# A change to a kernel

A Trainium2 kernel in raw Bass. Each change is traced through the code before it is run; then its result is given, and at the end why.

## The inputs

The reference program's inputs, by name, type and shape:

~~~text
L0_attn_x: float32 [16, 256, 128]
L0_attn_W: float32 [128, 384]
L0_ffn_router_w: float32 [8, 128]
L0_ffn_rg: float32 [8, 128, 512]
L0_ffn_ru: float32 [8, 128, 512]
L0_ffn_rd: float32 [8, 512, 128]
L0_ffn_sg: float32 [128, 1024]
L0_ffn_su: float32 [128, 1024]
L0_ffn_sd: float32 [1024, 128]
L1_attn_in_proj_weight: float32 [384, 128]
L1_attn_in_proj_bias: float32 [384]
L1_attn_out_proj_weight: float32 [128, 128]
L1_attn_out_proj_bias: float32 [128]
L1_ffn_w_red: float32 [128, 16]
L1_ffn_wg: float32 [8, 16]
L1_ffn_w1: float32 [8, 128, 512]
L1_ffn_b1: float32 [8, 512]
L1_ffn_w2: float32 [8, 512, 128]
L1_ffn_b2: float32 [8, 128]
~~~

## The kernel

This version passes the check below. Parts that the changes do not touch are left out, as marked.

~~~python
from contextlib import ExitStack
import numpy as np
import concourse.bass as bass
import concourse.mybir as mybir
F32 = mybir.dt.float32
BF16 = mybir.dt.bfloat16
I32 = mybir.dt.int32
U32 = mybir.dt.uint32
ALU = mybir.AluOpType
ACT = mybir.ActivationFunctionType
AX = mybir.AxisListType.X
P = 128
BATCH, SEQ, D = 16, 256, 128
T = BATCH * SEQ
NT = T // P
QT = SEQ // P
LN_EPS = 1e-5
NEG = -9e15
E0, I0, IS0 = 8, 512, 1024
CAP = 5 * T // 4 // E0
CT = CAP // P
SLOTS = E0 * CAP
HALF = CAP // 2
# ... lines 24 to 29 stand in the diff
MAX_BIAS = 8.0
PARTS = 3
TILE = 32
HG = P // TILE
KROWS = PARTS * PARTS * HD
LIN = KROWS
MROW = LIN + 2 * PARTS
KALL = MROW + PARTS
# ... lines 38 to 43 stand in the diff
E1, I1, GD = 8, 512, 16
TILES = NT + E1 - 1
ROW = D + 4
XR = 8
PART_TILES = 4
STATS_PARTS = NT // PART_TILES
ID_ROW = D + 1
NO_TOKEN = 1 << 20
W_ALL = 2 * I1 + I1 // P + D
EXP_LAG = 25
# ... lines 54 to 59 stand in the diff
TURN_OUT, COPY_OUT, OUT = BACK + 7, BACK + 9, BACK + 12
RESIDUAL, RESIDUAL_STATS, RESIDUAL_VARIANCE, ROOT_5 = BACK + 13, BACK + 14, BACK + 15, BACK + 16
NORM_5_0, NORM_5_1, TURN_5, COPY_5, ROUTER_5, LOGITS_5 = BACK + 18, BACK + 24, BACK + 27, BACK + 28, BACK + 31, BACK + 32
# ... lines 63 to 66 left out
QUADS = NT // QUAD
def bf16_parts(value):
    parts, rest = [], np.float32(value)
    for _ in range(PARTS):
# ... lines 71 to 94 left out
def alive(b, n):
    return not isinstance(b, int) or 0 <= b < n
def pipelined(eng, step, n, lag, peel=2, places=2, ahead=0):
    for b in range(peel):
        step(b, b % places)
    with eng.Fori(peel // places, (n - ahead) // places) as i:
        for k in range(places):
            step(places * i + k, k)
    for b in range(n - ahead, n + lag):
        step(b, b % places)
# ... lines 105 to 108 left out
def _build(nc, t, ctx):
# ... lines 110 to 113 left out
    bank = [ctx.enter_context(nc.psum_tensor(f"bank{n}", [P, 512], F32)) for n in range(8)]
    xw = sb("xw", [P, NT, ROW])
# ... lines 116 to 149 left out
    half = sb("half", [P, E1])
    tile_no = sb("tile_no", [P, TILES, E1])
    empty_row = sb("empty_row", [P, ROW])
    slot5 = sb("slot5", [P, NT, 1], U32)
    lg5 = sb("lg5", [P, NT, E1])
# ... lines 155 to 163 left out
    slope_row = sb("slope_row", [1, PARTS * NH])
    slope_col = sb("slope_col", [PARTS * NH, 1])
    ARENA = 36900
    arena = sb("arena", [P, ARENA])
    used = [0]
    def carve(shape, dt=F32):
        n = int(np.prod(shape[1:])) * (2 if dt == BF16 else 4) // 4
        a = arena[:, used[0]:used[0] + n]
        used[0] += n
        assert used[0] <= ARENA, used
        if dt != F32:
            a = a.bitcast(dt)
        if len(shape) > 2:
            names = "abcde"[:len(shape) - 1]
            a = a.rearrange(f"p ({' '.join(names)}) -> p {' '.join(names)}",
                            **{n: m for n, m in zip(names[1:], shape[2:])})
        return a
    hidden = carve([P, 2, IS0 // P, GT * P])
    after_hidden, used[0] = used[0], 0
# ... lines 183 to 196 left out
    rinv = carve([P, 2, QT])
    probsT = carve([P, QT, SEQ])
# ... lines 199 to 210 stand in the diff
    xg = carve([P, 2, CT, ID_ROW])
    xgT = carve([P, 2, CAP])
    eo = carve([P, 2, CT, D])
    r_rms = carve([P, NT])
    rk = [carve([P, NT, 2]) for _ in range(4)]
    send_rows = carve([P, 4, 2, ID_ROW])
    send_slot = sb("send_slot", [P, 4, 2], U32)
    after_routed = used[0]
# ... lines 219 to 224 stand in the diff
    norm3 = carve([P, 2, QT, 2])
    h3 = carve([P, 2, QT, D])
# ... lines 227 to 247 stand in the diff
    q_row = carve([P, SEQ], BF16)
    k_row = carve([P, SEQ], BF16)
    one_row = carve([P, SEQ], BF16)
    slope_rows = carve([P, SEQ], BF16)
    used[0] = after_routed
# ... lines 253 to 255 left out
    used[0] = 0
# ... lines 257 to 307 left out
    sent = [sem(f"sent{k}") for k in range(4)]
    gu_mm = sem("gu_mm")
    sil_done = sem("sil_done")
    hid_done = sem("hid_done")
    down_mm = sem("down_mm")
    down_read = sem("down_read")
# ... lines 314 to 323 left out
    back_rows_done = sem("back_rows_done")
# ... lines 325 to 341 left out
    qk3_in = [sem(f"qk3_in{k}") for k in range(RING)]
# ... lines 343 to 345 left out
    rows_set = sem("rows_set")
    factor_set = sem("factor_set")
    factored = sem("factored")
    rows_in = sem("rows_in")
# ... lines 350 to 403 left out
    part_dram = nc.dram_tensor("qk_parts", (2, 2, PARTS, P, SEQ), BF16).ap()
    def wait_apart(eng, *waits):
        for s, v in waits:
            eng.wait_ge(s, v)
            eng.sem_inc(waits_met, 1)
# ... lines 409 to 414 left out
    def _(sp):
        sp.dma_start(wqkv[:], t["L0_attn_W"]).then_inc(w_in, 16)
        for c in range(XC):
            n = NT // XC
            sp.dma_start(x[:, n * c:n * c + n, :], x_dram[:, n * c:n * c + n, :]).then_inc(x_in[c], 16)
        for dst, src in ((w3[:], t["w3"]), (w_out[:], t["w_out"]), (bqk[:], t["bqk"]),
                         (bv[:], t["bv"]), (bo[:], t["bo"].partition_broadcast(P))):
            sp.dma_start(dst, src).then_inc(w3_in, 16)
        sp.dma_start(w_router, t["L0_ffn_router_w"]).then_inc(w_shared_in, 16)
        sp.dma_start(w_sg, t["L0_ffn_sg"]).then_inc(w_shared_in, 16)
        sp.dma_start(w_su, t["L0_ffn_su"]).then_inc(w_shared_in, 16)
        sp.dma_start(w_sd, t["L0_ffn_sd"].rearrange("(c p) d -> p c d", p=P)).then_inc(w_shared_in, 16)
        for dst, src in ((w_redT[:], t["w_redT"]), (wgT[:], t["wgT"]), (wg_all[:], t["wg"].partition_broadcast(P))):
            sp.dma_start(dst, src).then_inc(w3_in, 16)
# ... lines 429 to 434 left out
                     empty_row[:].unsqueeze(1).to_broadcast([P, E1 * T // P, ROW])).then_inc(tables_in, 16)
        sp.wait_ge(slope_set, 2)
# ... lines 437 to 443 stand in the diff
        def load_expert(e, p):
            if alive(e, E0):
                if alive(e - 2, E0):
                    sp.wait_ge(xg_tr, e - 1)
                    sp.wait_ge(back_rows_done, e - 1)
# ... lines 449 to 452 left out
        load_weights(1, 1)
        for k in range(4):
# ... lines 455 to 471 stand in the diff
            if c >= 5:
# ... lines 473 to 495 stand in the diff
        sp.wait_ge(tables_in, 16)
        for n, (name, width) in enumerate((("w1", I1), ("w2", I1), ("b1", I1 // P))):
            at = (0, I1, 2 * I1)[n]
            sp.dma_start(w_all[:, :, at:at + width], t[name]).then_inc(tables_in, 16)
# ... lines 500 to 506 left out
        sp.wait_ge(sent5, 16 * NT)
        pipelined(sp, sorted_rows, TILES, 0, XR, XR, XR - 1)
# ... lines 509 to 511 left out
    def _(pool):
# ... lines 513 to 520 left out
        def rsqrt(n):
            lo = PART_TILES * (n % STATS_PARTS)
            r4 = rstd[:, lo:lo + PART_TILES]
            pool.wait_ge(var_done, n + 1)
            nc.gpsimd.tensor_scalar(r4, mean_var[:, lo:lo + PART_TILES, 1], LN_EPS, None, ALU.add).then_inc(eps_done, 1)
# ... lines 526 to 532 left out
        nc.gpsimd.iota(iota_e[:], pattern=[[0, NT], [1, E0]], base=0, channel_multiplier=0,
                       allow_small_or_imprecise_dtypes=True)
        nc.gpsimd.iota(back_id[:], pattern=[[2 * P, NT], [1, 2]], base=0, channel_multiplier=2,
                       allow_small_or_imprecise_dtypes=True)
        nc.gpsimd.iota(spare_slot[:], pattern=[[2 * P, NT], [1, 2]], base=SLOTS, channel_multiplier=2,
# ... lines 538 to 545 left out
        nc.gpsimd.memset(half[:], 0.5)
# ... lines 547 to 570 left out
        nc.gpsimd.tensor_tensor(inv_norm[:], inv_norm[:], half[:], ALU.pow).then_inc(norm_root, 1)
        def send(i):
            for k in range(4):
                if not isinstance(i, int):
                    pool.wait_ge(sent[k], 32 * i)
# ... lines 576 to 579 left out
            for k in range(4):
                for j in range(2):
                    nc.gpsimd.indirect_dma_start(out=xg_dram, out_offset=bass.IndirectOffsetOnAxis(ap=send_slot[:, k, j:j + 1], axis=0),
                                                 in_=send_rows[:, k, j, :], in_offset=None).then_inc(sent[k], 16)
# ... lines 584 to 586 left out
        with pool.Fori(1, NT // 4) as i:
# ... lines 588 to 593 left out
        def bias_strips():
            pool.wait_ge(slope_in, 16)
            strip(nc.gpsimd.iota(rel, pattern=[[1, SEQ + P]], base=-P, channel_multiplier=-1, allow_small_or_imprecise_dtypes=True))
            for h in range(FULL):
# ... lines 598 to 600 left out
                if n == PARTS:
# ... lines 602 to 604 left out
            for h in range(FULL, CLAMPED):
                f = factor[:, h - FULL, :]
                strip(nc.gpsimd.tensor_scalar(f, rel[:, P:P + SEQ], -SLOPES[h], MAX_BIAS, ALU.mult, ALU.add))
                strip(nc.gpsimd.tensor_scalar(f, f, 0.0, None, ALU.min))
            n = PARTS * NH
            strip(nc.gpsimd.memset(one_row[0:n], 1.0))
            strip(nc.gpsimd.iota(rel[0:n, 0:SEQ], pattern=[[1, SEQ]], base=0, channel_multiplier=0, allow_small_or_imprecise_dtypes=True))
            strip(nc.gpsimd.tensor_copy(q_row[0:n], rel[0:n, 0:SEQ]))
# ... lines 613 to 624 stand in the diff
                                             oob_is_err=False).then_inc(eo_out[p], 16)
        places(0)
# ... lines 627 to 632 left out
        def root(mean_var, shift, scale, done):
            nc.gpsimd.tensor_scalar(scale, mean_var[:, :, 1], LN_EPS, None, ALU.add).then_inc(root_step, 1)
# ... lines 635 to 654 left out
        def output_bias(c):
            pool.wait_ge(h3_done, c + 1)
            xs = x[:, QT * c:QT * c + QT, :]
            nc.gpsimd.tensor_tensor(xs, xs, bo[:].unsqueeze(1).to_broadcast([P, QT, D]), ALU.add).then_inc(bo_done, 1)
        def root5(e):
            pool.wait_ge(var5_done, e + 1)
            root(mv5[:, e % 2], xw[:, QT * e:QT * e + QT, D + 2], xw[:, QT * e:QT * e + QT, D + 3], rstd5_done)
        def apply_factor(n):
# ... lines 663 to 666 left out
            for k in range(QT):
                first = capped_from(h, k)
                if first < SEQ:
                    pr = prT3[:, n % PR, k, first:SEQ]
                    last = nc.gpsimd.tensor_tensor(pr, pr, factor[:, h - FULL, first - P * k:SEQ - P * k], ALU.mult)
# ... lines 672 to 680 left out
        def add5(q):
            found = picked_b[:, QUAD * q:QUAD * q + QUAD]
            pool.wait_ge(quad5, 2 * q + 1)
            nc.gpsimd.tensor_tensor(quad_sum[:, 0:2], found[:, 0:2], found[:, 2:4], ALU.add).then_inc(root_step, 1)
            pool.wait_ge(root_step, root_steps[0] + 1)
            nc.gpsimd.tensor_tensor(quad_sum[:, 2], quad_sum[:, 0], quad_sum[:, 1], ALU.add).then_inc(root_step, 1)
            root_steps[0] += 2
            pool.wait_ge(root_step, root_steps[0])
            nc.gpsimd.tensor_tensor(before_b[:], before_b[:], quad_sum[:, 2], ALU.add).then_inc(quad5, 1)
        for slot3 in range(FIRST_SLOT, LAST_SLOT):
# ... lines 691 to 713 left out
    def hidden_e(p):
        return hidden[:, p].rearrange("p c t -> p (c t)")[:, 0:I0 // P * CAP].rearrange("p (c t) -> p c t", t=CAP)
# ... lines 716 to 718 left out
    def _(dve):
        def link(ins):
            chain[0] += 1
            ins.then_inc(dve_chain, 1)
            dve.wait_ge(dve_chain, chain[0])
        def part_stats(k):
            dve.wait_ge(x_in[k * PART_TILES // (NT // XC)], 16)
# ... lines 726 to 735 left out
        def step(b, p):
# ... lines 737 to 746 left out
            if alive(c, BATCH):
# ... lines 748 to 751 left out
                for u in range(QT):
                    nc.vector.scalar_tensor_tensor(out=x[:, 2 * c + u, :], in0=bank[6 + q][:, P * u:P * u + P],
                                                   scalar=rinv[:, q, u:u + 1], in1=x[:, 2 * c + u, :],
                                                   op0=ALU.mult, op1=ALU.add).then_inc(att_done, 1)
# ... lines 756 to 765 left out
            if alive(c, BATCH):
# ... lines 767 to 776 left out
                for u in range(QT):
                    first = P * u
# ... lines 779 to 801 left out
        nc.vector.tensor_scalar(r_rms, ln_tmp[:], RMS_EPS, None, ALU.add).then_inc(ms_done, 1)
        def highest(values, best, lo=0, n=NT):
# ... lines 804 to 807 left out
        def first_of(index, onehot, lo=0, n=NT):
# ... lines 809 to 825 left out
        nc.vector.tensor_reduce(inv_norm[:], wg_all[:], AX, ALU.add).then_inc(sq_done, 1)
        logits, rest, rank = rt[0], rt[1], rt[2]
        weight, mine, fits, goes = rk
        def route_logits():
            dve.wait_ge(router_mm, NG)
# ... lines 831 to 841 left out
        def route_second():
            first_of(rs[2], oh[:, 1])
            nc.vector.tensor_tensor(rs[4], rs[3], rs[1], ALU.subtract).then_inc(d12_done, 1)
            nc.vector.tensor_tensor(picked_b, oh[:, 0], oh[:, 1], ALU.add).then_inc(picked, 1)
        def route_weights():
            dve.wait_ge(e2_done, 1)
            link(nc.vector.tensor_scalar(rs[6], rs[5], 1.0, None, ALU.add))
# ... lines 849 to 851 left out
        def route_rank(k):
            link(nc.vector.tensor_tensor(rt[3], oh[:, k], rank, ALU.mult))
            link(nc.vector.tensor_reduce(mine[:, :, k], rt[3], AX, ALU.add))
        def route_slots():
            link(nc.vector.tensor_scalar(fits, mine, float(CAP), None, ALU.is_lt))
            for k in range(2):
                last = nc.vector.scalar_tensor_tensor(out=goes[:, :, k], in0=rs[2 * k], scalar=float(CAP), in1=mine[:, :, k],
                                                      op0=ALU.mult, op1=ALU.add)
# ... lines 860 to 862 left out
            link(nc.vector.tensor_tensor(goes, goes, spare_slot[:], ALU.add))
# ... lines 864 to 895 left out
        def product(n, k, out, free):
            dve.wait_ge(sil_done, n + 1)
            if free is not None:
                dve.wait_ge(down_mm, free)
# ... lines 900 to 924 stand in the diff
                    nc.vector.tensor_copy(eo[:, p, 4, :], bank[7][:, 0:P]).then_inc(down_read, 1)
# ... lines 926 to 935 stand in the diff
            for u in range(QT):
                last = nc.vector.scalar_tensor_tensor(out=x[:, 2 * c + u, :], in0=given[:, p, 2 * u + k, :],
                                                      scalar=gate_w[:, 2 * c + u, k:k + 1], in1=x[:, 2 * c + u, :],
                                                      op0=ALU.mult, op1=ALU.add)
# ... lines 940 to 953 left out
        def row_max(n):
# ... lines 955 to 962 left out
            for u in range(QT):
                last = nc.vector.tensor_tensor_reduce(biased[n % 2 * QT + u], bank[n % 2][:, SEQ * u:SEQ * u + SEQ],
                                                      alibi[:, h, P * (1 - u):P * (1 - u) + SEQ], -1.0, BIG,
                                                      ALU.add, ALU.min, nmax3[:, c % 2, u, h:h + 1])
# ... lines 967 to 978 left out
        def divide(e, u):
            sums = bank[5][:].rearrange("p (n d) -> p n d", d=TILE)
            dve.wait_ge(ob_tr, QT * e + u + 1)
            nc.vector.reciprocal(rinv3[:, u], sums[:, :, HD]).then_inc(rinv3_done, 1)
# ... lines 983 to 985 left out
            nc.vector.tensor_tensor(o3[:, u].rearrange("p (h d) -> p h d", d=HD), sums[:, :, 0:HD],
                                    rinv3[:, u].unsqueeze(2).to_broadcast([P, NH, HD]), ALU.mult).then_inc(o3_done, 1)
        def residual(e):
            dve.wait_ge(bo_done, e + 1)
            dve.wait_ge(out3_mm, e + 1)
            xs = x[:, QT * e:QT * e + QT, :]
            nc.vector.tensor_tensor(xs, bank[5][:, 0:SEQ].rearrange("p (u d) -> p u d", d=D), xs, ALU.add).then_inc(res3_done, 1)
# ... lines 993 to 1042 left out
        for slot3 in range(FIRST_SLOT, LAST_SLOT):
# ... lines 1044 to 1083 left out
                residual(c)
            if (c := batch_at(slot3, RESIDUAL_STATS)) is not None:
# ... lines 1086 to 1091 stand in the diff
                                            op0=ALU.mult, op1=ALU.add))
        link(nc.vector.tensor_scalar(counts, counts, float(P - 1), None, ALU.add))
# ... lines 1094 to 1096 left out
        link(nc.vector.tensor_tensor_scan(upto, ones_t[:, 0:E1], counts, 0.0, ALU.mult, ALU.add))
        link(nc.vector.tensor_tensor(first, upto, counts, ALU.subtract))
        begun = oh.rearrange("p a t e -> p (a t e)")[:, 0:TILES * E1].rearrange("p (j e) -> p j e", e=E1)
        link(nc.vector.tensor_tensor(begun, tile_no[:], first.unsqueeze(1).to_broadcast([P, TILES, E1]), ALU.is_ge))
        link(nc.vector.tensor_reduce(owner, begun, AX, ALU.add))
        link(nc.vector.memset(upto[:, 0:1], 0.0))
        link(nc.vector.tensor_scalar(upto[:, 1:E1], counts[:, 0:E1 - 1], -1.0, float(T // P), ALU.mult, ALU.add))
        nc.vector.tensor_scalar(tile_expert[:], owner, -1.0, None, ALU.add)
        link(nc.vector.tensor_tensor(begun, begun, upto.unsqueeze(1).to_broadcast([P, TILES, E1]), ALU.mult))
        link(nc.vector.tensor_reduce(owner, begun, AX, ALU.add))
        link(nc.vector.tensor_tensor(owner, owner, tile_no[:, :, 0], ALU.add))
# ... lines 1108 to 1110 left out
        def tile_step(j, p):
            if alive(j, TILES):
# ... lines 1113 to 1115 left out
                nc.vector.tensor_scalar(hj[:, p % 2], xr[:, p, 0:D], xr[:, p, D + 3:D + 4], xr[:, p, D + 2:D + 3],
                                        ALU.mult, ALU.add).then_inc(hj_done, 1)
# ... lines 1118 to 1122 left out
            if alive(c, TILES):
# ... lines 1124 to 1126 left out
                nc.vector.scalar_tensor_tensor(out=rj[:, q2], in0=bank[4 + q2][:, 0:D], scalar=xr[:, r, D:D + 1],
                                               in1=xr[:, r, 0:D], op0=ALU.mult, op1=ALU.add).then_inc(rj_done, 1)
        pipelined(dve, tile_step, TILES, 3, XR, XR, XR - 1)
    @block.scalar
    def _(act):
# ... lines 1132 to 1165 left out
        pipelined(act, step, BATCH, 2, 4)
        def keep_xT(g, p):
            act.wait_ge(tr4_done, g + 1)
            nc.scalar.activation(xfT[:, bass.ds(GT * P * g, GT * P)], bank[p][:], ACT.Copy).then_inc(xfT_done, 1)
        pipelined(act, keep_xT, NG, 0)
        def silu(n, k, width):
            act.wait_ge(gu_mm, n + 1)
            if not isinstance(n, int) or n >= 2:
                act.wait_ge(hid_done, n - 1)
            nc.scalar.activation(sil[:, k, 0:width], bank[2 + k][:, 0:width], ACT.Silu).then_inc(sil_done, 1)
        def shared(g, p):
            for c in range(8):
                silu(8 * g + c, c % 2, GT * P)
# ... lines 1179 to 1196 stand in the diff
            if n >= PR:
                act.wait_ge(pv3_mm, n // HG - PR // HG + 1)
            nc.scalar.activation(prT3[:, n % PR].rearrange("p k t -> p (k t)"), bank[2 + n % 2][:], ACT.Exp).then_inc(exp3_done, 1)
        def keep_group(g):
            act.wait_ge(pv3_mm, g + 1)
            c, k = divmod(g, NH // HG)
            if k == 0 and c >= 1:
                act.wait_ge(ob_tr, QT * c)
            nc.scalar.activation(oTu[:, k, :], bank[4][:, 0:SEQ], ACT.Copy).then_inc(po_copied, 1)
# ... lines 1206 to 1219 left out
        def values(c):
            act.wait_ge(v3_mm, c + 1)
            if c >= VRING:
                act.wait_ge(pv3_mm, NH // HG * (c - VRING + 1))
            for u in range(QT):
                last = nc.scalar.activation(v3[:, c % VRING, u, :, 0:HD],
                                            bank[6][:, SEQ + D * u:SEQ + D * u + D].rearrange("p (h d) -> p h d", d=HD), ACT.Copy)
# ... lines 1227 to 1234 left out
        def copy_max(c):
# ... lines 1236 to 1238 left out
            nc.scalar.activation(max_rows[0:PARTS * NH, c % 2], bank[6][0:PARTS * NH, 0:P].bitcast(BF16), ACT.Copy).then_inc(max_rows_done, 1)
        def send_max(c):
            wait_apart(act, (max_rows_done, c + 1))
            act.dma_start(qs[MROW:KALL, c % RING], max_rows[0:PARTS * NH, c % 2]).then_inc(max_in[c % 2], 16)
        def copy_oT(e):
# ... lines 1244 to 1246 left out
            nc.scalar.activation(oT3, bank[5][:, 0:SEQ], ACT.Copy).then_inc(oT3_done, 1)
        def norm5(e, u):
# ... lines 1249 to 1253 left out
            last = nc.scalar.activation(h5[:, e % 2, u, :], x[:, i, :], ACT.Identity, scale=xw[:, i, D + 3:D + 4],
# ... lines 1255 to 1257 left out
        def turned5(e):
# ... lines 1259 to 1261 left out
            nc.scalar.activation(h5T, bank[7][:, 0:SEQ], ACT.Copy).then_inc(h5T_done, 1)
        def keep_logits(e):
            act.wait_ge(router5_mm, e + 1)
            nc.scalar.activation(lg5[:, QT * e:QT * e + QT, :].rearrange("p t e -> p (t e)"), bank[7][:, SEQ:SEQ + QT * E1], ACT.Copy).then_inc(lg5_done, 1)
        def exp5(q):
# ... lines 1267 to 1273 stand in the diff
            if n is not None:
                exponent(n)
            n = head_at(slot3, KEEP)
            if n is not None and n % HG == HG - 1:
                keep_group(n // HG)
# ... lines 1279 to 1301 left out
                turned5(c)
            if (c := batch_at(slot3, LOGITS_5)) is not None:
# ... lines 1304 to 1309 stand in the diff
                if alive(j - 2, TILES):
                    act.wait_ge(up_mm, j - 1)
# ... lines 1312 to 1321 left out
        pipelined(act, tile_step, TILES, 1, 4, 4, 3)
    @block.tensor
    def _(pe):
# ... lines 1325 to 1381 left out
        pipelined(pe, step, BATCH, 2, 4)
        pe.wait_ge(w_shared_in, 64)
        def turn_rows(g):
# ... lines 1385 to 1387 left out
            for j in range(GT):
                last = nc.tensor.transpose(bank[g % 2][:, P * j:P * j + P], xf[:, GT * g + j, :], ident[:])
            last.then_inc(tr4_done, 1)
        def route(g):
            pe.wait_ge(xfT_done, g + 1)
            for i in range(GT * g, GT * g + GT):
                last = nc.tensor.matmul(bank[6][:, E0 * i:E0 * i + E0], xfT[:, P * i:P * i + P], w_router, start=True, stop=True)
# ... lines 1395 to 1397 left out
        for g in range(NG):
            if g + 1 < NG:
# ... lines 1400 to 1411 left out
        def gate_up(n, k, width, wg, wu, rhs):
            if not isinstance(n, int) or n >= 2:
                pe.wait_ge(hid_done, n - 1)
            nc.tensor.matmul(bank[2 + k][:, 0:width], wg, rhs, start=True, stop=True)
# ... lines 1416 to 1422 stand in the diff
                            xfT[:, bass.ds(512 * g, 512)])
                if isinstance(g, int) and g == 0 and c == 5:
                    pe.wait_ge(picked, 1)
# ... lines 1426 to 1434 stand in the diff
                    for j in range(GT):
                        for f in range(8):
# ... lines 1437 to 1443 stand in the diff
                if alive(s - 1, E0):
                    pe.wait_ge(xgT_done, s)
# ... lines 1446 to 1449 left out
            for k in range(8):
                if alive(e, E0):
                    c, half = k // 2, k % 2
# ... lines 1453 to 1464 stand in the diff
                                                    hidden_e(p)[:, f, P * j:P * j + P], w_ed[:, p, f, :],
# ... lines 1466 to 1471 stand in the diff
            if c >= 1:
                pe.wait_ge(v3_done, c)
# ... lines 1474 to 1496 left out
        def score(n):
            c, h = divmod(n, NH)
# ... lines 1499 to 1505 stand in the diff
            for u in range(QT):
                last = nc.tensor.matmul(bank[n % 2][:, SEQ * u:SEQ * u + SEQ], qs[0:rows, c % RING, h, P * u:P * u + P],
                                        ks[0:rows, c % RING, h, :], start=True, stop=True)
            last.then_inc(s3_mm, 1)
        def turn_max(c):
# ... lines 1511 to 1517 left out
            for u in range(QT):
                last = nc.tensor.transpose(bank[6][0:PARTS * NH, P // 2 * u:P // 2 * u + P // 2].bitcast(BF16),
                                           max_part[:, u].rearrange("p a h -> p (a h)"), ident_b[:])
            last.then_inc(max_tr, 1)
        def score_turned(n):
# ... lines 1523 to 1527 left out
            for k in range(QT):
                out = bank[2 + n % 2][:, SEQ * k:SEQ * k + SEQ]
                biases = range(BIAS_PARTS[h]) if h < FULL else ()
                last = nc.tensor.matmul(out, ks[0:KALL, c % RING, h, P * k:P * k + P], qs[0:KALL, c % RING, h, :],
# ... lines 1532 to 1536 left out
        def weigh(g, u):
            c, k = divmod(g, NH // HG)
            if u == 0:
                pe.wait_ge(exp3_done, HG * (g + 1))
                if k * HG < CLAMPED:
                    pe.wait_ge(factored, factors_to(HG * g + HG - 1))
                if k == 0:
# ... lines 1544 to 1549 stand in the diff
            if u == QT - 1:
                last.then_inc(pv3_mm, 1)
        def turn_back(e, u):
            pe.wait_ge(po_copied, NH // HG * (e + 1))
# ... lines 1554 to 1557 left out
            for g in range(NH // HG):
                last = nc.tensor.transpose(bank[5][:, P * g:P * g + P], oTu[:, g, P * u:P * u + P], ident[:])
            last.then_inc(ob_tr, 1)
        def turn_out(e):
            pe.wait_ge(o3_done, QT * (e + 1))
            for u in range(QT):
                last = nc.tensor.transpose(bank[5][:, P * u:P * u + P], o3[:, u, :], ident[:])
            last.then_inc(oT3_tr, 1)
        def project_out(e):
            pe.wait_ge(oT3_done, e + 1)
            for u in range(QT):
                last = nc.tensor.matmul(bank[5][:, D * u:D * u + D], oT3[:, P * u:P * u + P], w_out[:], start=True, stop=True)
            last.then_inc(out3_mm, 1)
        def turn5(e):
# ... lines 1572 to 1575 left out
            for u in range(QT):
                last = nc.tensor.transpose(bank[7][:, P * u:P * u + P], h5[:, e % 2, u, :], ident[:])
            last.then_inc(tr5, 1)
        def route5(e):
# ... lines 1580 to 1582 left out
            for u in range(QT):
                last = nc.tensor.matmul(bank[7][:, SEQ + E1 * u:SEQ + E1 * u + E1], h5T[:, P * u:P * u + P], w_gate[:], start=True, stop=True)
# ... lines 1585 to 1598 left out
                             before_b[:].unsqueeze(1).to_broadcast([P, QUAD, E1]), start=False, stop=True).then_inc(count5_mm, 1)
        for slot3 in range(FIRST_SLOT, LAST_SLOT):
# ... lines 1601 to 1606 stand in the diff
            if n is not None:
                score_turned(n)
            n = head_at(slot3, WEIGH_0)
            if n is not None and n % HG == HG - 1:
                weigh(n // HG, 0)
            n = head_at(slot3, WEIGH_1)
            if n is not None and n % HG == HG - 1:
                weigh(n // HG, 1)
            if (c := batch_at(slot3, TURN)) is not None:
                turn(c)
            if (c := batch_at(slot3, VALUE)) is not None:
# ... lines 1618 to 1623 stand in the diff
                turn_back(c, 0)
            if (c := batch_at(slot3, TURN_1)) is not None:
# ... lines 1626 to 1663 left out
        pipelined(pe, tile_step, TILES, 2, 4, 4, 3)
# ... lines 1665 to 1698 left out
~~~

## The check

Each version is built for the chip and then run in the instruction-level simulator with its race detector on. The run must end, and the outputs must be finite and agree with the reference within bounds. A version can fail by a data race, a semaphore race, a deadlock, NaN or inf, wrong values, a read of memory that it has not written, or a refusal by the build. The simulator fills memory that was never written with NaN and refuses most reads of bytes that still belong to an earlier tile.

## Change 1, to the kernel above

~~~diff
--- before.py
+++ after.py
@@ -24,6 +24,10 @@
 RMS_EPS = float(np.finfo(np.float32).eps)
 GT = 4
 NG = NT // GT
+NGM = NG - 2
+CHUNKS = IS0 // P
+LATER = CHUNKS * (NG - NGM)
+BEGUN = CHUNKS * NGM + 8 * E0
 BIG = 3e38
 NH, HD = 16, 8
 SLOPES = [float(np.float32(2.0 ** (-0.5 * (i + 1)))) for i in range(NH)]
@@ -38,6 +42,7 @@
 FULL = 2
 CLAMPED = 9
 RING = 4
+ROWS_FIRST = 16 * (5 * RING - 3)
 PR = 3 * HG
 VRING = 5
 QK_SCALE = float(HD) ** -0.5
@@ -54,6 +59,13 @@
 COMBINE_0, COMBINE_1, STATS, VARIANCE, ROOT, NORM_0, NORM_1, OUTPUT_BIAS = -42, -41, -38, -37, -36, -34, -33, -29
 TURN, HT, QK, Q_COPY, K_COPY, PARTS_QK, VALUE, VALUES = -32, -31, -27, -26, -25, -24, -25, -21
 SPLIT_MAX_0, SPLIT_MAX_1, TURN_MAX, COPY_MAX, SEND_MAX = NH + 1, NH + 2, NH + 4, NH + 5, NH + 6
+LATER_FIRST = 8
+LATER_GATE = {8: -20, 9: -8, 10: -6, 11: 0, 12: 1, 13: 6, 14: 9, 15: 12}
+LATER_UP = {8: -20, 9: -8, 10: -6, 11: 0, 12: 3, 13: 8, 14: 10, 15: 13}
+LATER_SILU = {8: -19, 9: -8, 10: -6, 11: -3, 12: 1, 13: 6, 14: 9, 15: 12}
+LATER_PRODUCT = {8: -19, 9: -8, 10: -4, 11: 0, 12: 4, 13: 9, 14: 11, 15: 14}
+LATER_DOWN = [{-25: (1, 2, 3)}, {15: (0,), 17: (1,), 18: (2,), 19: (3,)}]
+LATER_ADD = [-18, 20]
 FACTOR, WEIGH_0, WEIGH_1, KEEP = EXP_LAG + 2, EXP_LAG + 6, EXP_LAG + 7, EXP_LAG + 8
 BACK = NH - 1 + KEEP + 1
 TURN_0, DIVIDE_0, TURN_1, DIVIDE_1 = BACK, BACK + 2, BACK + 3, BACK + 4
@@ -199,12 +211,14 @@
     used[0] = max(used[0], after_hidden)
     xf = carve([P, NT, D])
     xfT = carve([P, T])
-    used[0] += 2 * GT * (D + P)
     w_router = carve([P, E0])
     w_sg = carve([P, IS0])
     w_su = carve([P, IS0])
     w_sd = carve([P, IS0 // P, D])
     sil = carve([P, 2, GT * P])
+    after_sil = used[0]
+    hidden_later = carve([P, CHUNKS, GT * P])
+    used[0] = after_sil
     w_eg = carve([P, 2, I0])
     w_eu = carve([P, 2, I0])
     w_ed = carve([P, 2, I0 // P, D])
@@ -219,6 +233,15 @@
     used[0] = 0
     qs = carve([P, RING, NH, SEQ], BF16)
     ks = carve([P, RING, NH, SEQ], BF16)
+    prT3 = carve([P, PR, QT, SEQ])
+    oTu = carve([P, NH // HG, SEQ])
+    rinv3 = carve([P, QT, NH])
+    o3 = carve([P, QT, D])
+    oT3 = carve([P, SEQ])
+    bn5 = carve([P, 2, QT, 6])
+    mv5 = carve([P, 2, QT, 2])
+    h5 = carve([P, 2, QT, D])
+    h5T = carve([P, SEQ])
     given = carve([P, 2, 2 * QT, D])
     bn3 = carve([P, 2, QT, 6])
     mv = carve([P, 2, QT, 2])
@@ -227,21 +250,12 @@
     hT3 = carve([P, SEQ])
     qkf = carve([P, 2, SEQ])
     part = carve([P, 2, PARTS, SEQ], BF16)
-    v3 = carve([P, VRING, QT, NH, TILE])
     biased = [rt[k].rearrange("p t e -> p (t e)") for k in range(4)]
     nmax3 = carve([P, 2, QT, NH])
     max_rest = carve([P, QT, NH])
     max_part = carve([P, QT, PARTS, NH], BF16)
     max_rows = carve([P, 2, SEQ], BF16)
-    oTu = carve([P, NH // HG, SEQ])
-    rinv3 = carve([P, QT, NH])
-    o3 = carve([P, QT, D])
-    oT3 = carve([P, SEQ])
-    prT3 = carve([P, PR, QT, SEQ])
-    bn5 = carve([P, 2, QT, 6])
-    mv5 = carve([P, 2, QT, 2])
-    h5 = carve([P, 2, QT, D])
-    h5T = carve([P, SEQ])
+    v3 = carve([P, VRING, QT, NH, TILE])
     used[0] = max(used[0], after_routed)
     strip_a = carve([P, sum(BIAS_PARTS[:FULL]), SEQ + P], BF16)
     factor = carve([P, FACTORS, SEQ])
@@ -437,7 +451,7 @@
         sp.dma_start(slope_col[:], slope_row[:]).then_inc(slope_in, 16)
         def load_weights(e, p):
             if alive(e - 2, E0):
-                sp.wait_ge(down_mm, NG + e - 1)
+                sp.wait_ge(down_mm, NGM + e - 1)
             sp.dma_start(w_eg[:, p], t["L0_ffn_rg"][bass.ds(e, 1)].rearrange("a d f -> d (a f)")).then_inc(ew_in[p], 16)
             sp.dma_start(w_eu[:, p], t["L0_ffn_ru"][bass.ds(e, 1)].rearrange("a d f -> d (a f)")).then_inc(ew_in[p], 16)
             sp.dma_start(w_ed[:, p], t["L0_ffn_rd"][bass.ds(e, 1)].rearrange("a (c f) d -> f (a c) d", f=P)).then_inc(ew_in[p], 16)
@@ -455,17 +469,23 @@
             sp.wait_ge(sent[k], 32 * NT // 4)
         pipelined(sp, load_expert, E0, 0, 4)
         def replicate(c):
+            if c == 2:
+                sp.wait_ge(rows_in, ROWS_FIRST + 128)
             wait_apart(sp, (parts_done, c + 1), *([(qk3_in[(c - 2) % RING], 128 * ((c - 2) // RING + 1))] if c >= 2 else []))
             sp.dma_start(part_dram[c % 2].rearrange("w a p t -> p (w a) t"), part.rearrange("p w a t -> p (w a) t")).then_inc(parts_out[c % 2], 16)
             wait_apart(sp, (parts_out[c % 2], 16 * (c // 2 + 1)), *([(st3_mm, NH * (c - RING + 1))] if c >= RING else []))
             rows = part_dram[c % 2].rearrange("w a (d h) t -> w (a d) h t", d=HD)
             n = PARTS * HD
-            for i in range(PARTS):
-                sp.dma_start(qs[n * i:n * i + n, c % RING], rows[0]).then_inc(qk3_in[c % RING], 16)
-                left = n - HD * i
-                sp.dma_start(ks[n * i:n * i + left, c % RING], rows[1, HD * i:n]).then_inc(qk3_in[c % RING], 16)
-                if i:
-                    sp.dma_start(ks[n * i + left:n * i + n, c % RING], rows[1, 0:HD * i]).then_inc(qk3_in[c % RING], 16)
+            for lo, hi in ((0, NH // 2), (NH // 2, NH)) if c == 0 else ((0, NH),):
+                landed = rows_in if lo else qk3_in[c % RING]
+                if lo:
+                    sp.wait_ge(rows_in, ROWS_FIRST)
+                for i in range(PARTS):
+                    sp.dma_start(qs[n * i:n * i + n, c % RING, lo:hi], rows[0][:, lo:hi]).then_inc(landed, 16)
+                    left = n - HD * i
+                    sp.dma_start(ks[n * i:n * i + left, c % RING, lo:hi], rows[1, HD * i:n][:, lo:hi]).then_inc(landed, 16)
+                    if i:
+                        sp.dma_start(ks[n * i + left:n * i + n, c % RING, lo:hi], rows[1, 0:HD * i][:, lo:hi]).then_inc(landed, 16)
         def load_given(c):
             if c >= 2:
                 wait_apart(sp, (comb_done, c - 1))
@@ -473,23 +493,30 @@
                 wait_apart(sp, (max_in[(c - 5) % 2], 16 * ((c - 5) // 2 + 1)))
             sp.dma_start(given[:, c % 2].rearrange("p (u k) d -> p u (k d)", u=QT),
                          back_dram[2 * SEQ * c:2 * SEQ * (c + 1)].rearrange("(u p k) d -> p u (k d)", u=QT, p=P)).then_inc(given_in[c % 2], 16)
+        def constant_rows(rows, rings):
+            for dst, first, src in rows:
+                for r in rings:
+                    sp.dma_start(dst[first:first + PARTS, r], src[0:PARTS * NH]).then_inc(rows_in, 16)
+        sp.wait_ge(rows_set, 1)
+        sp.wait_ge(gu_mm, 8 * NGM)
+        key_rows = (ks, LIN, slope_rows), (ks, LIN + PARTS, k_row), (ks, MROW, one_row)
+        constant_rows(key_rows, range(RING - 1))
+        sp.wait_ge(down_mm, NGM + E0)
+        constant_rows(((qs, LIN, q_row), (qs, LIN + PARTS, slope_rows)), range(RING))
         for k in range(2):
             sp.wait_ge(eo_out[k], 16 * CT * E0 // 2)
         load_given(0)
         load_given(1)
-        sp.wait_ge(rows_set, 1)
-        for r in range(RING):
-            for dst, first, src in ((qs, LIN, q_row), (qs, LIN + PARTS, slope_rows), (ks, LIN, slope_rows),
-                                    (ks, LIN + PARTS, k_row), (ks, MROW, one_row)):
-                sp.dma_start(dst[first:first + PARTS, r], src[0:PARTS * NH]).then_inc(rows_in, 16)
         load_given(2)
         replicate(0)
         load_given(3)
-        sp.wait_ge(rows_in, 16 * 5 * RING)
         replicate(1)
         for c in range(BATCH):
             if alive(c + 4, BATCH):
                 load_given(c + 4)
+            if c + 2 == RING - 1:
+                sp.wait_ge(gu_mm, BEGUN + 2 * LATER)
+                constant_rows(key_rows, (RING - 1,))
             if alive(c + 2, BATCH):
                 replicate(c + 2)
         sp.wait_ge(st3_mm, NH * BATCH)
@@ -613,12 +640,16 @@
             strip(nc.gpsimd.tensor_scalar(k_row[0:n], rel[0:n, 0:SEQ], -1.0, None, ALU.mult))
             nc.gpsimd.tensor_scalar(slope_rows[0:n], one_row[0:n], slope_col[:, 0:1], None, ALU.mult).then_inc(rows_set, 1)
         bias_strips()
+        for k in range(4):
+            pool.wait_ge(sent[k], 32 * NT // 4)
+        pool.wait_ge(rows_set, 1)
+        nc.gpsimd.memset(v3.rearrange("p b u h d -> p (b u h d)"), 1.0).then_inc(rows_set, 1)
         def places(e):
             pool.wait_ge(xg_in[e % 2], 16 * (e // 2 + 1))
             nc.gpsimd.tensor_copy(back_row[:, e, :, 0], xg[:, e % 2, :, D]).then_inc(back_rows_done, 1)
         def give_back(e):
             p = e % 2
-            wait_apart(pool, (back_rows_done, e + 1), (down_read, NG + e + 1))
+            wait_apart(pool, (back_rows_done, e + 1), (down_read, NGM + e + 1))
             for j in range(CT):
                 nc.gpsimd.indirect_dma_start(out=back_dram, out_offset=bass.IndirectOffsetOnAxis(ap=back_row[:, e, j, :], axis=0),
                                              in_=eo[:, p, j, :], in_offset=None, bounds_check=2 * T - 1,
@@ -900,25 +931,25 @@
             nc.vector.tensor_tensor(out, sil[:, k, 0:out.shape[1]], bank[4 + k][:, 0:out.shape[1]], ALU.mult).then_inc(hid_done, 1)
         def shared(g, p):
             for c in range(8):
-                if alive(g, NG):
-                    product(8 * g + c, c % 2, hidden[:, p, c, :], g - 1 if alive(g - 2, NG) else None)
+                if alive(g, NGM):
+                    product(8 * g + c, c % 2, hidden[:, p, c, :], g - 1 if alive(g - 2, NGM) else None)
                     if isinstance(g, int):
                         between_products(8 * g + c)
                 d, q = g - 1, 1 - p
-                if c == 4 and alive(d, NG):
+                if c == 4 and alive(d, NGM):
                     dve.wait_ge(down_mm, d + 1)
                     xs = x[:, bass.ds(GT * d, GT), :]
                     nc.vector.tensor_tensor(xs, bank[6 + q][:].rearrange("p (j d) -> p j d", d=D), xs, ALU.add).then_inc(down_read, 1)
-        pipelined(dve, shared, NG, 1, 4)
+        pipelined(dve, shared, NGM, 1, 4)
         def routed(s, p):
             e, q = s - 1, 1 - p
             for k in range(8):
                 if alive(e, E0):
                     c, half = k // 2, k % 2
-                    product(8 * NG + 8 * e + k, half, hidden_e(q)[:, c, HALF * half:HALF * half + HALF], NG + e - 1 if alive(e - 2, E0) else NG)
+                    product(8 * NGM + 8 * e + k, half, hidden_e(q)[:, c, HALF * half:HALF * half + HALF], NGM + e - 1 if alive(e - 2, E0) else NGM)
                 d = s - 2
                 if k == 4 and alive(d, E0):
-                    dve.wait_ge(down_mm, NG + d + 1)
+                    dve.wait_ge(down_mm, NGM + d + 1)
                     if alive(d - 2, E0):
                         dve.wait_ge(eo_out[p], eo_count(d, p))
                     nc.vector.tensor_copy(eo[:, p, 0:4, :], bank[6][:].rearrange("p (j d) -> p j d", d=D))
@@ -926,10 +957,23 @@
         pipelined(dve, routed, E0, 2, 4)
         dve.wait_ge(w3_in, 128)
         link(nc.vector.tensor_scalar(bqk[:, 0:1], bqk[:, 0:1], QK_SCALE, None, ALU.mult))
-        link(nc.vector.memset(v3.rearrange("p b u h d -> p (b u h d)"), 1.0))
+        def later_product(i):
+            dve.wait_ge(sil_done, BEGUN + i + 1)
+            dve.wait_ge(gu_mm, BEGUN + 2 * i + 2)
+            if i % CHUNKS == 0:
+                dve.wait_ge(down_mm, NGM + E0 + i // CHUNKS)
+            nc.vector.tensor_tensor(hidden_later[:, i % CHUNKS, :], sil[:, i % 2], bank[3][:], ALU.mult).then_inc(hid_done, 1)
+        def later_add(g):
+            dve.wait_ge(down_mm, NGM + E0 + g + 1)
+            xs = x[:, GT * (NGM + g):GT * (NGM + g) + GT, :]
+            nc.vector.tensor_tensor(xs, bank[4 + g][:].rearrange("p (j d) -> p j d", d=D), xs, ALU.add).then_inc(down_read, 1)
+        for i in range(LATER_FIRST):
+            later_product(i)
         def combine(c, k):
             p = c % 2
             if k == 0:
+                if QT * c == GT * NGM:
+                    dve.wait_ge(down_read, NGM + E0 + NG - NGM)
                 dve.wait_ge(given_in[p], 16 * (c // 2 + 1))
             else:
                 dve.wait_ge(comb_a, 2 * c + 2)
@@ -1086,6 +1130,12 @@
                 residual_stats(c)
             if (c := batch_at(slot3, RESIDUAL_VARIANCE)) is not None:
                 residual_variance(c)
+            for i, at in LATER_PRODUCT.items():
+                if slot3 == at:
+                    later_product(i)
+            for g in range(NG - NGM):
+                if slot3 == LATER_ADD[g]:
+                    later_add(g)
         counts, first, upto = tile_rs[:, 0], tile_rs[:, 1], tile_rs[:, 2]
         dve.wait_ge(count5_mm, QUADS + 1)
         link(nc.vector.scalar_tensor_tensor(out=counts, in0=iota_e[:, 0, :], scalar=-float(T), in1=bank[7][:, 0:E1],
@@ -1179,18 +1229,18 @@
                 if isinstance(g, int) and 8 * g + c == 6:
                     act.wait_ge(d12_done, 1)
                     nc.scalar.activation(rs[5], rs[4], ACT.Exp).then_inc(e2_done, 1)
-        pipelined(act, shared, NG, 0)
+        pipelined(act, shared, NGM, 0)
         def routed(s, p):
             if alive(s, E0):
                 act.wait_ge(xg_tr, s + 1)
                 if alive(s - 2, E0):
-                    act.wait_ge(gu_mm, 8 * NG + 8 * (s - 1))
+                    act.wait_ge(gu_mm, 8 * NGM + 8 * (s - 1))
                 nc.scalar.activation(xgT[:, p, 0:512], bank[0][:], ACT.Copy)
                 nc.scalar.activation(xgT[:, p, 512:CAP], bank[1][:, 0:P], ACT.Copy).then_inc(xgT_done, 1)
             e = s - 1
             if alive(e, E0):
                 for k in range(8):
-                    silu(8 * NG + 8 * e + k, k % 2, HALF)
+                    silu(8 * NGM + 8 * e + k, k % 2, HALF)
         pipelined(act, routed, E0, 1, 4)
         def exponent(n):
             act.wait_ge(st3_mm, n + 1)
@@ -1267,7 +1317,13 @@
             act.wait_ge(picked5, q + 1)
             less = oh[:, 1, QUAD * q:QUAD * q + QUAD]
             nc.scalar.activation(less, less, ACT.Exp).then_inc(exp5_done, 1)
-        act.wait_ge(rows_set, 1)
+        def later_silu(i):
+            act.wait_ge(gu_mm, BEGUN + 2 * i + 1)
+            act.wait_ge(hid_done, BEGUN + i - 1)
+            nc.scalar.activation(sil[:, i % 2], bank[2][:], ACT.Silu).then_inc(sil_done, 1)
+        for i in range(LATER_FIRST):
+            later_silu(i)
+        act.wait_ge(rows_set, 2)
         nc.scalar.activation(factor.rearrange("p h t -> p (h t)"), factor.rearrange("p h t -> p (h t)"), ACT.Exp).then_inc(factor_set, 1)
         for slot3 in range(FIRST_SLOT, LAST_SLOT):
             n = head_at(slot3, EXP_LAG + 1)
@@ -1304,6 +1360,9 @@
                 keep_logits(c)
             if (q := quad_at(slot3, EXP_5)) is not None:
                 exp5(q)
+            for i, at in LATER_SILU.items():
+                if slot3 == at:
+                    later_silu(i)
         def tile_step(j, p):
             if alive(j, TILES):
                 act.wait_ge(trj, j + 1)
@@ -1416,7 +1475,7 @@
             nc.tensor.matmul(bank[4 + k][:, 0:width], wu, rhs, start=True, stop=True).then_inc(gu_mm, 1)
         def shared(g, p):
             for c in range(8):
-                if alive(g, NG):
+                if alive(g, NGM):
                     if c == 0:
                         pe.wait_ge(xfT_done, g + 1)
                     gate_up(8 * g + c, c % 2, 512, w_sg[:, P * c:P * c + P], w_su[:, P * c:P * c + P],
@@ -1426,9 +1485,9 @@
                     pe.wait_ge(gate_done, 1)
                     count(count_mm)
                 d, q = g - 1, 1 - p
-                if c == 1 and alive(d, NG):
+                if c == 1 and alive(d, NGM):
                     pe.wait_ge(hid_done, 8 * (d + 1))
-                    if alive(d - 2, NG):
+                    if alive(d - 2, NGM):
                         pe.wait_ge(down_read, d - 1)
                     elif d == 1:
                         pe.wait_ge(slots_done, 1)
@@ -1437,7 +1496,7 @@
                             last = nc.tensor.matmul(bank[6 + q][:, D * j:D * j + D], hidden[:, q, f, P * j:P * j + P],
                                                     w_sd[:, f, :], start=(f == 0), stop=(f == 7))
                     last.then_inc(down_mm, 1)
-        pipelined(pe, shared, NG, 1, 4)
+        pipelined(pe, shared, NGM, 1, 4)
         def routed(s, p):
             if alive(s, E0):
                 pe.wait_ge(xg_in[p], 8 * (s - p) + 16)
@@ -1453,12 +1512,12 @@
                     if k == 0:
                         pe.wait_ge(xgT_done, e + 1)
                         pe.wait_ge(ew_in[q], 24 * (e - q) + 48)
-                    gate_up(8 * NG + 8 * e + k, half, HALF, w_eg[:, q, P * c:P * c + P], w_eu[:, q, P * c:P * c + P],
+                    gate_up(8 * NGM + 8 * e + k, half, HALF, w_eg[:, q, P * c:P * c + P], w_eu[:, q, P * c:P * c + P],
                             xgT[:, q, HALF * half:HALF * half + HALF])
                 d = s - 2
                 if k == 1 and alive(d, E0):
-                    pe.wait_ge(hid_done, 8 * NG + 8 * (d + 1))
-                    pe.wait_ge(down_read, NG + d)
+                    pe.wait_ge(hid_done, 8 * NGM + 8 * (d + 1))
+                    pe.wait_ge(down_read, NGM + d)
                     for j in range(CT):
                         for f in range(I0 // P):
                             last = nc.tensor.matmul(bank[6 + j // 4][:, D * (j % 4):D * (j % 4) + D],
@@ -1466,6 +1525,27 @@
                                                     start=(f == 0), stop=(f == I0 // P - 1))
                     last.then_inc(down_mm, 1)
         pipelined(pe, routed, E0, 2, 4)
+        def later_gate(i):
+            c = i % CHUNKS
+            pe.wait_ge(sil_done, BEGUN + i)
+            nc.tensor.matmul(bank[2][:], w_sg[:, P * c:P * c + P], xfT[:, 512 * (NGM + i // CHUNKS):512 * (NGM + i // CHUNKS) + 512],
+                             start=True, stop=True).then_inc(gu_mm, 1)
+        def later_up(i):
+            c = i % CHUNKS
+            pe.wait_ge(hid_done, BEGUN + i)
+            nc.tensor.matmul(bank[3][:], w_su[:, P * c:P * c + P], xfT[:, 512 * (NGM + i // CHUNKS):512 * (NGM + i // CHUNKS) + 512],
+                             start=True, stop=True).then_inc(gu_mm, 1)
+        def later_down(g, j):
+            pe.wait_ge(hid_done, BEGUN + CHUNKS * (g + 1))
+            for f in range(CHUNKS):
+                last = nc.tensor.matmul(bank[4 + g][:, D * j:D * j + D], hidden_later[:, f, P * j:P * j + P], w_sd[:, f, :],
+                                        start=(f == 0), stop=(f == CHUNKS - 1))
+            if j == GT - 1:
+                last.then_inc(down_mm, 1)
+        for i in range(LATER_FIRST):
+            later_gate(i)
+            later_up(i)
+        later_down(0, 0)
         pe.wait_ge(w3_in, 128)
         def turn(c):
             pe.wait_ge(h3_done, c + 1)
@@ -1499,7 +1579,11 @@
             if h == 0:
                 pe.wait_ge(qk3_in[c % RING], 128 * (c // RING + 1))
             if n == 0:
-                pe.wait_ge(rows_in, 16 * 5 * RING)
+                pe.wait_ge(rows_in, ROWS_FIRST)
+            if n == NH // 2:
+                pe.wait_ge(rows_in, ROWS_FIRST + 128)
+            if n == NH * (RING - 1):
+                pe.wait_ge(rows_in, 16 * 5 * RING + 128)
             rows = KROWS if h < CLAMPED else MROW
             if n >= 2:
                 pe.wait_ge(max3_done, n - 1)
@@ -1544,6 +1628,8 @@
                     pe.wait_ge(v3_done, c + 1)
                 if g >= 1:
                     pe.wait_ge(po_copied, g)
+                else:
+                    pe.wait_ge(down_read, NGM + E0 + NG - NGM)
             for j in range(HG):
                 last = nc.tensor.matmul(bank[4][TILE * j:TILE * j + TILE, 0:SEQ], v3[:, c % VRING, u, HG * k + j, :],
                                         prT3[:, (HG * g + j) % PR, u, :], start=(u == 0), stop=(u == QT - 1))
@@ -1601,6 +1687,11 @@
             n = head_at(slot3, 0)
             if n is not None:
                 score(n)
+            for i in range(LATER_FIRST, LATER):
+                if slot3 == LATER_GATE[i]:
+                    later_gate(i)
+                if slot3 == LATER_UP[i]:
+                    later_up(i)
             if (q := quad_at(slot3, COUNT_5)) is not None:
                 count5(q)
             n = head_at(slot3, EXP_LAG)
@@ -1618,6 +1709,9 @@
                 project_v(c)
             if (c := batch_at(slot3, QK)) is not None:
                 project_qk(c)
+            for g in range(NG - NGM):
+                for j in LATER_DOWN[g].get(slot3, ()):
+                    later_down(g, j)
             if (c := batch_at(slot3, TURN_MAX)) is not None:
                 turn_max(c)
             if (c := batch_at(slot3, TURN_0)) is not None:
~~~

### Trace

1. The diff, hunk by hunk.
- Constants: NGM=6, CHUNKS=8, LATER=16, BEGUN=48+64=112, ROWS_FIRST=16*17=272, slot tables.
- Arena: a 2048-word gap goes; `hidden_later` is laid over what follows `sil`; `prT3`, `oTu`, `h5` and others move up to follow `ks`; `v3` moves last.
- sp: counts on NGM; `replicate(0)` split by heads over `qk3_in[0]` and `rows_in`; `constant_rows` early, ring 3 later.
- pool: `v3` memset, `rows_set` to 2; `give_back` on NGM.
- dve, act, pe: shared expert runs 6 groups; groups 6 and 7 become `later_*` on banks 2, 3, 4, 5, `hidden_later`, `sil`, `gu_mm`, `sil_done`, `hid_done`, `down_mm`, `down_read`.
- pe: waits on `rows_in` at n=0, 8, 48, and on `down_read` at the first `weigh`.

2. `rows_in`. Key rows 3*3 plus query rows 2*4 make 17 DMAs, 272. The second half of `replicate(0)` has 2+3+3=8 DMAs, 128, issued after `sp.wait_ge(rows_in, ROWS_FIRST)`. The last three DMAs follow the wait for 400 in `replicate(2)` and end at 448 = 16*20+128. Each threshold is a full total before anything further is issued, so no wait can be met by other increments. `qk3_in[0]` still gets 128 from the first half. This closes.

3. Counts of the later groups. The 112 old pairs leave gu_mm, sil_done and hid_done at 112. `later_gate(0)` waits sil_done 112 (bank 2 read); `later_up(0)` waits hid_done 112. `later_silu(i)` needs gu_mm 113+2i, `later_product(i)` 114+2i. For i=0, 7, 15 these are 113/114, 127/128, 143/144. `later_silu(i)` waits hid_done 111+i, which is product i-2, the last reader of `sil[:, i % 2]`. The counts agree.

4. Does a slot order block? `LATER_SILU[11]` is -3 while `LATER_GATE[11]` is 0, so ACT waits there for PE. PE from -3 to 0 has turns at -32, -16, 0 (after the gate), QK at -11 and 5, VALUE at -9 and 7, and `score(0)`, which needs batch 0 parts from slot -24. None needs ACT beyond -3. `later_up(14)` at 10 needs product 13 at DVE slot 9, after score 9. `later_up(15)` at 13 needs product 14 at 11. `later_down(1, ·)` at 15 needs product 15 at 14. sp's wait for gu_mm 144 comes after `load_given(5)`, which needs send_max(0) at 22 anyway, and PE reaches 144 at slot 13. No cycle.

5. Banks. Bank 4 in `later_down(0, 0)` follows hid_done 120, so its DVE readers are finished. Banks 2 and 3 return to `score_turned` at slot 25, after PE waited hid_done 128. Bank 4 returns at `weigh`, with down_read 6+8+2=16. Column groups in bank 4+g are accumulated one after another, each with its own start, so an earlier finished group loses only has_written bits, as the Trainium skill's PSUM page describes. x rows 24 to 31 are guarded at c=12 by down_read 16. These close.

6. Arena. The start of `xf` depends on lines left out; with A=8192 (after_hidden) xfT is 12288 to 16384 and groups 6 and 7 are 15360 to 16384, inside `ks` ring 3. Rings 0 to 2 end at 14336, covering xf and xfT groups 0 to 3. sp waits `sent` and gu_mm 48 before those rows, down_mm 14 before `qs` (over hidden), and gu_mm 144 before ring 3. `prT3` at 16384 covers w_sg, w_su, w_sd and sil, first written at slot 26. `given` at 24896 lies past hidden_later's end, 24584. `v3` at 28408 overlaps send_rows' tail and bias scratch; pool waits sent 256 and rows_set 1 first. These close for that A.

7. What does `hidden_later` cover? Independently of A it starts at w_eg. w_eg, w_eu and w_ed are 1024 words each, 3072; hidden_later is 8*512=4096. So its last 1024 words lie on `xg`, [2, 5, 129]. Chunk 6 covers xg words 0 to 511; chunk 7 covers 512 to 1023. Parity 1 starts at word 645, and its column D for j=0 and 1 is at 773 and 902, both inside chunk 7.

8. Who reads xg last? PE's transposes and pool's `nc.gpsimd.tensor_copy(back_row[:, e, :, 0], xg[:, e % 2, :, D]).then_inc(back_rows_done, 1)`. For e=7 that copy reads words 773 and 902. Is it ordered before `later_product(7)`?
- `later_product(0)` waits down_mm 14, an increment from PE. PE's gating is xg_in, xgT_done, ew_in, hid_done and down_read in the printed lines; none comes from pool's places(7).
- sil_done and gu_mm come from ACT and PE, which wait on each other and on DVE. rows_set comes before places(0) on pool.
- DVE's own wait on pool work is `dve.wait_ge(eo_out[p], eo_count(d, p))`. For d=7 it protects the eo slot last used by expert 5. Its helper is not printed; that purpose needs give_back(5), 16*5*3=240.
- give_back(5) waits `(back_rows_done, e + 1)`=6, places(5). places(7) is named only by give_back(7).
- sp's `load_expert(7)` waits back_rows_done 6, again places(5).

9. Could pool's program order help? Lines 627 to 632 are left out. Only `places(0)` is printed, which may mean one place ahead: places(6), give_back(5), places(7), give_back(6). Then eo_out of expert 5 says nothing of places(7). Even an earlier issue would not by itself be a completion wait. The old overwriters of xg came after sp's full waits on `eo_out[k]`, 320 each, which include give_back(7) and so places(7). `later_product(0..7)` runs before `combine`, hence before any `given_in` wait carries that order to DVE.

10. The same region against DMA and PE: load_expert(7) is ordered through xg_in and PE; transposes through down_mm 14. Only the pool read remains open. In time pool is probably well ahead, since expert 7's products and down matmuls still follow, so values would likely be right; the fault is an unordered read and write.

11. Weighing. Counters, slots, banks and row DMAs hold. The leading fault is DVE's write of hidden_later chunk 7 over xg while pool's places(7) read is ordered by no printed wait. Only the unseen pool order or eo_count leaves doubt. The forecast is that the race detector reports a data race there.

Verdict before the run: it fails with a data race (chance of passing: 27 in 100).

### Result

The version failed with a data race.

~~~text
RaceCondition: Single-core race (core 0)
WRITE(arena) without proper synchronization with prior op READ(arena) which is Pool instruction #306, but this WRITE is only synchronized with Pool instructions through #300.
Prior Instruction I-1410 :  PL TensorCopy wait:S[xg_in0]>=64 out=[dt.uint32@back_row_set+30:[[40, 128], [1, 5]]] in=[dt.float32@arena_set+23688:[[36900, 128], [129, 5]]]  update:S[back_rows_done]++1
Current Instruction I-3624 : DVE TensorTensor wait:S[gu_mm]>=126 out=[dt.float32@arena_set+23560:[[36900, 128], [1, 512]]] in=[dt.float32@arena_set+19464:[[36900, 128], [1, 512]], dt.float32@bank3_set:[[512, 128], [1, 512]]] op=AluOpType.mult  update:S[hid_done]++1
~~~

## Trying a fix

Steps 7 and 8 found it. The message shows places(6), Pool #306, reading at 23688; DVE's later_product(6) (gu_mm 126) writes 23560 to 24071, ordered only through #300. DVE must wait for all eight back_rows_done before these products, which covers places(7) and chunk 7 too.

~~~diff
--- before.py
+++ after.py
@@ -968,4 +968,5 @@
             xs = x[:, GT * (NGM + g):GT * (NGM + g) + GT, :]
             nc.vector.tensor_tensor(xs, bank[4 + g][:].rearrange("p (j d) -> p j d", d=D), xs, ALU.add).then_inc(down_read, 1)
+        dve.wait_ge(back_rows_done, E0)
         for i in range(LATER_FIRST):
             later_product(i)
~~~

Eight copies, one per expert, complete before the wait passes, so both reads of xg precede chunks 6 and 7. Nothing later should raise back_rows_done. Pool can reach places(7) because its down_read counts come from the routed loop, which DVE has finished, so no cycle appears. The remaining risk is a second fault in left-out lines, in the moved arena layout or the banks, that this race hid. Chance of passing: 77 in 100.

The patched version passed the check.

The run confirms that the added wait removes the reported race and completes, with no second fault; the patched version was not run on a chip. It cures the fault. "DVE must wait for all eight back_rows_done before these products" is too strong: only products 6 and 7 touch `xg`. The same wait inside `later_product` at `i == 6` would order both of them and leave products 0 to 5 free of it (not run). That Pool can reach `places(7)` rests partly on left-out lines.

## Why change 1 failed

Where two engines touch the same bytes and at least one of them writes, they need a completion order between them, and being ahead in time is not one. The Trainium skill's architecture page calls unsynchronised access by two engines a real hazard. Before the change the 2048-word gap put `xg` at 25608, past the old `v3` memset, and its later overwriters came after sp's full `eo_out` waits. A late Pool copy would take corrupted row ids on a chip (not run).

The trace in hindsight. The forecast before the first run was right. Steps 7 and 8 decided it, and both hold on the overlap and on the missing order.

Steps 7 and 11 are incomplete. They follow chunk 7 against `places(7)`, words 773 and 902. Parity 0 has column D at words 128, 257, 386, 515 and 644, so chunk 6 already meets `places(6)`, the reported pair.

Step 6 assumed A=8192. The message's sil offset confirms it: 19464-11272=8192.

Steps 8 and 9 left a doubt over the unprinted `eo_count` and a guessed order after `places(0)`. The message settles it for `places(6)`, and the patched version passes with the direct wait.

To carry over. When a new buffer is laid over a chain of dead arena buffers, add up which ones it reaches and list every engine that reads each. A small side read, such as Pool's copy of an id column, must also be complete before a new writer on another engine, through a wait of its own or through another wait that implies its completion.
